# A change to a kernel

A Trainium2 kernel in raw Bass. Each change is traced through the code before it is run; then its result is given, and at the end why.

## The inputs

From the reference program:

~~~python
kernel_name = 'mk_xattn_ffn_d2_seqx_r8_66b887'
~~~

The reference program's inputs, by name, type and shape:

~~~text
x: float32 [4, 256, 512]
ctx_4096: float32 [4, 1601, 512]
L0_xattn_Wq: float32 [512, 512]
L0_xattn_bq: float32 [512]
L0_xattn_Wk: float32 [512, 512]
L0_xattn_bk: float32 [512]
L0_ffn_w_up: float32 [2048, 512]
L0_ffn_w_down: float32 [512, 2048]
L1_xattn_Wq: float32 [512, 4096]
L1_xattn_Wk: float32 [512, 512]
L1_xattn_Wv: float32 [512, 512]
L1_xattn_Wo: float32 [4096, 512]
L1_ffn_base_W: float32 [512, 512]
L1_ffn_gate_W: float32 [28, 512]
L1_ffn_lora_A: float32 [28, 8, 512]
L1_ffn_lora_B: float32 [28, 512, 8]
~~~

## The kernel

This version passes the check below. Parts that the changes do not touch are left out, as marked.

~~~python
import concourse.bass as bass
from concourse import mybir
from contextlib import ExitStack
import math
fp32 = mybir.dt.float32
fp16 = mybir.dt.float16
bf16 = mybir.dt.bfloat16
u32 = mybir.dt.uint32
ALU = mybir.AluOpType
ACT = mybir.ActivationFunctionType
AX = mybir.AxisListType
NB = 4
NTOK = 256
QT = NTOK // 128
NT = NB * QT
D = 512
DC = D // 128
NC = 1601
KT0 = -(-NC // 128)
# ... lines 20 to 26 stand in the diff
NK = NTOK + NC
KT1 = -(-NK // 128)
NCP = NC + NC % 2
NKP = NTOK + NCP
NE, RANK, TOPK_SCALE = 28, 8, 2.0
NR = NE * RANK
EPS = 1e-5
MAGIC = 1.5 * 2.0 ** 23
SX = 64.0
SW = 1024.0
SQ = 512.0
# ... lines 38 to 41 left out
CUT_TILES = [range(4 * j, min(4 * j + 4, KT0)) for j in range(len(CUT0))]
# ... lines 43 to 46 left out
class Chain:
    def __init__(self, eng, sem, base=0):
        self.eng, self.sem, self.base, self.n = eng, sem, base, 0
    def __call__(self, ins):
        self.n += 1
        ins.then_inc(self.sem, 1)
        self.eng.wait_ge(self.sem, self.base + self.n)
# ... lines 54 to 56 left out
def layer_norm_stats(nc, dve, chain, K, stats, s_var, s_pow, moments):
    mv, ve, yh = stats
    for n in moments:
        last = row_moments(nc, K, n)
    if moments:
        chain(last)
    for n in range(NT):
        last = nc.vector.bn_aggr(mv[:, n, :], K["st"][:, n, :])
    chain(last)
    nc.vector.tensor_scalar(ve[:, :], mv[:, :, 1], EPS, None, ALU.add).then_inc(s_var, 1)
    dve.wait_ge(s_var, 1)
    dve.wait_ge(s_pow, 1)
    chain(nc.vector.tensor_tensor(yh[:, 1, :], yh[:, 0, :], yh[:, 0, :], ALU.mult))
    chain(nc.vector.tensor_tensor(yh[:, 1, :], yh[:, 1, :], ve[:, :], ALU.mult))
    chain(nc.vector.tensor_scalar(yh[:, 1, :], yh[:, 1, :], -0.5, 1.5, ALU.mult, ALU.add))
    nc.vector.tensor_tensor(yh[:, 2, :], yh[:, 0, :], yh[:, 1, :], ALU.mult).then_inc(s_var, 1)
    dve.wait_ge(s_var, 2)
def stats_tiles(sb, tag):
    return sb("mv" + tag, [128, NT, 2], fp32), sb("ve" + tag, [128, NT], fp32), sb("yh" + tag, [128, 3, NT], fp32)
def build(nc, x, ctx4, Wq0, bq0, Wk0, bk0, Wup, Wdn, Wq1, Wk1, Wv1, Wo1, baseW, gateW, loraA, loraB, out):
    k_scr = nc.dram_tensor("k_scr", (NB, KVH, 128, 2 * NCP), fp16, kind="Internal").ap()
# ... lines 78 to 80 left out
    with ExitStack() as keep:
        def sbk(name, shape, dt):
            return keep.enter_context(nc.sbuf_tensor(name, shape, dt))
        ps = keep.enter_context(nc.psum_tensor("ps", [128, 8, 512], fp32))
        K = {
            "id32": sbk("id32", [128, 128], fp32),
            "id16": sbk("id16", [128, 128], fp16),
            "x": sbk("x_all", [128, NT, D], fp32),
            "wk": sbk("wk_split", [128, 2, DC, 512], fp16),
            "wv": sbk("wv_split", [128, 2, DC, 512], fp16),
# ... lines 91 to 94 left out
        with ExitStack() as a:
            M = {
                "m": a.enter_context(nc.sbuf_tensor("m_split", [128, 2, DC, 512], fp16)),
# ... lines 98 to 133 stand in the diff
        sp.wait_ge(ready, b * KT0 + t1)
        sp.dma_start_transpose(M["ctT"][:, s, t0:t1].rearrange("p t c n -> p (t c) n"),
                               M["nat"][:, s, t0:t1, :].rearrange("p t d -> p (t d)")).then_inc(M["turned"][j], 16)
# ... lines 137 to 140 left out
def normalised_tokens(nc, K, M, b):
    mv, _, yh = M["stats"]
    for q in range(QT):
        nc.vector.tensor_scalar(M["xln"][:, q, :], K["x"][:, bass.ds(b * QT + q, 1), :].rearrange("p a d -> p (a d)"),
                                mv[:, bass.ds(b * QT + q, 1), 0:1].rearrange("p a c -> p (a c)"),
# ... lines 146 to 155 stand in the diff
        def sb(name, shape, dt):
            return c.enter_context(nc.sbuf_tensor(name, shape, dt))
        def sem(name):
            return c.enter_context(nc.semaphore(name))
        raw = sb("w_raw", [128, 3, DC, 512], fp32)
# ... lines 161 to 163 left out
        s_w = [sem(f"p_w{i}") for i in range(3)]
        s_var, s_pow, s_ch = sem("p_var"), sem("p_pow"), sem("p_ch")
        s_b, s_xin, s_id, s_hi, s_lo, s_m, s_mh, s_ml, s_col, s_wb = (
            sem(n) for n in ("p_b", "p_x", "p_id", "p_hi", "p_lo", "p_m", "p_mh", "p_ml", "p_col", "p_wb"))
        block = c.enter_context(nc.Block())
        weights = (Wq0, Wk0, Wk1)
        @block.sync
# ... lines 171 to 177 stand in the diff
        def _(pool):
            nc.gpsimd.memset(M["nat"][64:128, :, KT0 - 1, :], 0.0).then_inc(s_id, 1)
            pool.wait_ge(s_id, 1)
# ... lines 181 to 187 stand in the diff
            pool.wait_ge(s_var, 1)
            nc.gpsimd.tensor_tensor(M["stats"][2][:, 0, :], M["stats"][1][:, :], K["mhalf"][:, :], ALU.pow).then_inc(s_pow, 1)
        @block.scalar
        def _(act):
            act.dma_start(bcol[:, 0, :], bq0.rearrange("(c p) -> p c", p=128), allow_slow_non_contiguous=True).then_inc(s_b, 16)
            act.dma_start(bcol[:, 1, :], bk0.rearrange("(c p) -> p c", p=128), allow_slow_non_contiguous=True).then_inc(s_b, 16)
            def weight_hi(i):
                dst = (spl[:, 0, 0], spl[:, 1, 0], K["wk"][:, 0])[i]
                act.wait_ge(s_w[i], 16)
                nc.scalar.activation(dst, raw[:, i], ACT.Copy, scale=SW).then_inc(s_hi, 1)
# ... lines 198 to 216 left out
        def _(dve):
            def weight_lo(i):
                hi, lo = ((spl[:, 0, 0], spl[:, 0, 1]), (spl[:, 1, 0], spl[:, 1, 1]),
# ... lines 220 to 251 left out
        def _(pe):
# ... lines 253 to 268 left out
def attention0(nc, ps, K, M, ctx4, Wq1, Wo1, Wup, Wdn, k_scr, v_scr, wq_scr, wo_scr):
    with ExitStack() as c:
        def sb(name, shape, dt):
            return c.enter_context(nc.sbuf_tensor(name, shape, dt))
# ... lines 273 to 288 stand in the diff
        rs = sb("rs0", [128, QT, 4], fp32)
        TB, PB = 4, 6
        NG = -(-KT0 // 4)
# ... lines 292 to 297 left out
        p_order += [("v", kt) for kt in range(KT0)]
        pj = {name: n for n, name in enumerate(p_order)}
        PJ = len(pj)
# ... lines 301 to 318 stand in the diff
        block = c.enter_context(nc.Block())
        def tbank(n):
            return ps[:, TB + n % 2, :]
        def pbank(n):
            return ps[:, PB + n % 2, :]
        rows = context_rows
# ... lines 325 to 334 left out
        def piece(b, i):
            if i < 8:
                return Wq1[i // 2 * 128:(i // 2 + 1) * 128, bass.ds(b * 1024 + i % 2 * 512, 512)], wq_scr[bass.ds(b, 1), i]
# ... lines 338 to 364 stand in the diff
                value_stores(b, 3, *VPARTS[3])
            def value_stores(b, k, t0, t1):
# ... lines 367 to 392 stand in the diff
                act.wait_ge(w_lo, b * NP + i + 1)
# ... lines 394 to 403 left out
            def exps(b, q, some):
                if some[0] == 0:
                    act.wait_ge(bias_ready, b * QT + q + 1)
                for j in some:
                    o, w = CUT0[j]
                    nc.scalar.activation(prob[:, o:o + w], ps[:, j, 0:w], ACT.Exp, bias=mx[:, q, 6:7],
                                         scale=1.0 / (SQ * SX), accum_out=rs[:, q, j:j + 1]).then_inc(s_free, 1)
            def keys_hi(b, h, some=range(4)):
                if some[0] == 0:
                    act.wait_ge(k_stored[h % 2], 16 * (2 * b + h // 2 + 1))
                for j in some:
                    o, w = CUT0[j]
                    act.wait_ge(p_ready, p_at(b, "k", h, j))
                    nc.scalar.activation(kst[:, h % 2, 0, o:o + w], pbank(pj["k", h, j])[:, 0:w], ACT.Copy,
                                         scale=1.0 / SW).then_inc(p_hi, 1)
# ... lines 419 to 426 left out
            def query(b, i):
                n = pj["q", i]
                act.wait_ge(p_ready, p_at(b, "q", i))
                nc.scalar.activation(q32[:, i, :], pbank(n)[:, 0:NTOK], ACT.Identity, bias=M["qb"][:, i:i + 1],
                                     scale=SQ / math.sqrt(D) / (SX * SW)).then_inc(p_free[n % 2], 1)
# ... lines 432 to 435 left out
            def batch(b, more):
# ... lines 437 to 439 left out
                for q in range(QT):
                    act.wait_ge(t_ready, t_at(b, "ln", q))
                    nc.scalar.activation(xT[:, 0, :, q * 128:(q + 1) * 128],
                                         tbank(tj["ln", q]).rearrange("p (c n) -> p c n", c=DC), ACT.Copy,
                                         scale=SX).then_inc(t_hi, 1)
# ... lines 445 to 473 left out
                    weights_hi(b, 8 + g)
# ... lines 475 to 484 stand in the diff
                        if kt % 4 == 0:
                            act.wait_ge(M["loaded"][kt // 4], b * 16 + 32)
                        natural_hi(nc, M, kt)
            act.wait_ge(M["wv_loaded"], 16)
            nc.scalar.activation(K["wv"][:, 0], M["wv_raw"][:, :, :], ACT.Copy, scale=SW).then_inc(wv_hi, 1)
# ... lines 490 to 493 left out
        def _(dve):
            def lo(dst, src, scale, hi, done):
                nc.vector.scalar_tensor_tensor(dst, src, scale, hi, ALU.mult, ALU.subtract).then_inc(done, 1)
# ... lines 497 to 506 left out
            def keys_lo(b, h, some=range(4)):
# ... lines 508 to 512 left out
                if j == 3:
                    dve.wait_ge(p_free[n % 2], b * (PJ // 2) + n // 2 + 2)
                    dve.sem_inc(k_staged, 1)
            def probs_lo(b, q, groups=range(NG)):
                for g in groups:
                    t = min(4, KT0 - 4 * g)
                    n, r = tj["p", q, g], rows(4 * g)
                    dve.wait_ge(t_hi, t_hi_at(b, "p", q, g))
                    lo(pT[0:r, 1, 4 * g:4 * g + t, :].rearrange("p t n -> p (t n)"), tbank(n)[0:r, 0:t * 128], SP_,
                       pT[0:r, 0, 4 * g:4 * g + t, :].rearrange("p t n -> p (t n)"), t_free[n % 2])
# ... lines 523 to 537 stand in the diff
                chain(nc.vector.reciprocal(mx[:, q, 7:8], mx[:, q, 7:8]))
                chain(nc.vector.tensor_scalar(mx[:, q, 7:8], mx[:, q, 7:8], 1.0 / (SP_ * SX), None, ALU.mult))
            def attended(b, q):
# ... lines 541 to 543 left out
                nc.vector.scalar_tensor_tensor(xs, pbank(n), mx[:, q, 7:8], xs, ALU.mult,
                                               ALU.add).then_inc(p_free[n % 2], 1)
                dve.wait_ge(p_free[n % 2], b * (PJ // 2) + n // 2 + 2)
                row_moments(nc, K, b * QT + q)
# ... lines 548 to 554 stand in the diff
                for q in range(QT):
                    n = tj["ln", q]
                    dve.wait_ge(t_hi, t_hi_at(b, "ln", q))
                    lo(xT[:, 1, :, q * 128:(q + 1) * 128], tbank(n).rearrange("p (c n) -> p c n", c=DC), SX,
                       xT[:, 0, :, q * 128:(q + 1) * 128], t_free[n % 2])
# ... lines 560 to 577 stand in the diff
                weights_lo(b, 3)
# ... lines 579 to 609 stand in the diff
                    if kt in [t1 for _, t1 in VPARTS]:
# ... lines 611 to 618 stand in the diff
                dve.wait_ge(p_free[n % 2], b * (PJ // 2) + n // 2 + 2)
                dve.sem_inc(v_staged, 1)
                assert chain.n == CH, chain.n
# ... lines 622 to 630 stand in the diff
                pe.sem_inc(s, 1)
            pe.sem_inc(s_free, 4)
# ... lines 633 to 678 left out
            def query(b, i):
                out = p_take(b, "q", i)
                for j in range(DC):
# ... lines 682 to 688 stand in the diff
                    pe.wait_ge(xln_ready, b * QT + q + 1)
                    out = t_take(b, "ln", q)
                    for i in range(DC):
                        last = nc.tensor.transpose(out[:, i * 128:(i + 1) * 128], xln[:, q, i * 128:(i + 1) * 128],
# ... lines 693 to 706 left out
                for q in range(QT):
# ... lines 708 to 713 stand in the diff
                pe.wait_ge(q_lo, (b + 1) * DC)
# ... lines 715 to 729 left out
                for kt in range(KT0):
                    r = rows(kt)
                    out = p_take(b, "v", kt)
                    for i in range(DC):
# ... lines 734 to 839 stand in the diff
        hT = sb("h_intT", [128, FC, 128], bf16)
        xln = sb("xlnf", [128, QT, D], fp32)
        xq = sb("xq", [128, QT, D], bf16)
        xqT = sb("xqT", [128, QT, DC, 128], bf16)
# ... lines 844 to 846 left out
        (chain_s, xq_ready, xt_ready, xt_done, up_ready, relu_done,
         hb_ready, ht_ready, ht_done, dn_ready, dn_done, unit_ready) = (sem(n) for n in (
             "chain", "xq_ready", "xt_ready", "xt_done", "up_ready", "relu_done",
             "hb_ready", "ht_ready", "ht_done", "dn_ready", "dn_done", "unit_ready"))
# ... lines 851 to 858 stand in the diff
            pe.sem_inc(relu_done, 4)
            def turn_tokens(n, q):
                pe.wait_ge(xq_ready, n + 1)
                pe.wait_ge(xt_done, n + 1)
                for i in range(DC):
                    last = nc.tensor.transpose(ps[:, 6, 0:256].bitcast(bf16)[:, i * 128:(i + 1) * 128],
                                               xq[:, q, i * 128:(i + 1) * 128], id_b[:, :])
                last.then_inc(xt_ready, 1)
            def up(n, q):
                pe.wait_ge(xt_done, n + 2)
# ... lines 869 to 875 stand in the diff
                pe.wait_ge(hb_ready, n + 1)
# ... lines 877 to 903 left out
        def _(act):
# ... lines 905 to 934 left out
        def _(dve):
# ... lines 936 to 970 left out
            def result(n, q):
                dve.wait_ge(dn_ready, n + 1)
                nc.vector.scalar_tensor_tensor(xs(n), ps[:, 7, :], sh[:, q, 2:3], xs(n), ALU.mult,
                                               ALU.add).then_inc(dn_done, 1)
            def body(b, more):
# ... lines 976 to 982 left out
                if more:
# ... lines 984 to 989 stand in the diff
            quantised_hidden(0, 0, chain, first=True)
            with dve.Fori(0, NB - 1) as b:
                body(b, True)
            body(NB - 1, False)
def attention1(nc, ps, K, k_scr, v_scr, wq_scr, wo_scr):
# ... lines 995 to 1002 left out
    with ExitStack() as c:
        def sb(name, shape, dt):
            return c.enter_context(nc.sbuf_tensor(name, shape, dt))
        def sem(name):
            return c.enter_context(nc.semaphore("c_" + name))
# ... lines 1008 to 1047 left out
        block = c.enter_context(nc.Block())
# ... lines 1049 to 1093 left out
        def _(pool):
            nc.gpsimd.memset(hl[:, :, :, NK:NKA], 0.0).then_inc(consts, 1)
# ... lines 1096 to 1336 left out
def layer_norm_turned(nc, ps, K, xT, scale, tag, loads):
    with ExitStack() as c:
        def sb(name, shape, dt):
            return c.enter_context(nc.sbuf_tensor(name + tag, shape, dt))
        def sem(name):
            return c.enter_context(nc.semaphore(tag + "n_" + name))
        xln = sb("xlnn", [128, NT, D], fp32)
        stats = stats_tiles(sb, "n")
        mv, ve, yh = stats
        var_ready, pow_ready, chain_s, xln_ready, t_ready, t_hi, t_lo = (
            sem(n) for n in ("var_ready", "pow_ready", "chain", "xln_ready", "t_ready", "t_hi", "t_lo"))
        block = c.enter_context(nc.Block())
        @block.sync
        def _(sp):
            loads(sp)
        @block.gpsimd
        def _(pool):
            pool.wait_ge(var_ready, 1)
            nc.gpsimd.tensor_tensor(yh[:, 0, :], ve[:, :], K["mhalf"][:, :], ALU.pow).then_inc(pow_ready, 1)
        @block.vector
        def _(dve):
            def low(n):
                dve.wait_ge(t_hi, n + 1)
                nc.vector.scalar_tensor_tensor(xT[:, 1, :, n * 128:(n + 1) * 128],
                                               ps[:, n % 4, :].rearrange("p (c n) -> p c n", c=DC), scale,
                                               xT[:, 0, :, n * 128:(n + 1) * 128], ALU.mult,
                                               ALU.subtract).then_inc(t_lo, 1)
            layer_norm_stats(nc, dve, Chain(dve, chain_s), K, stats, var_ready, pow_ready, range(NT))
            for n in range(NT):
                nc.vector.tensor_scalar(xln[:, n, :], K["x"][:, n, :], mv[:, n, 0:1], yh[:, 2, n:n + 1],
                                        ALU.subtract, ALU.mult).then_inc(xln_ready, 1)
                if n >= 3:
                    low(n - 3)
            for n in range(NT - 3, NT):
                low(n)
        @block.tensor
        def _(pe):
            for n in range(NT):
                pe.wait_ge(xln_ready, n + 1)
                if n >= 4:
                    pe.wait_ge(t_lo, n - 3)
                for i in range(DC):
                    last = nc.tensor.transpose(ps[:, n % 4, i * 128:(i + 1) * 128],
                                               xln[:, n, i * 128:(i + 1) * 128], K["id32"][:, :])
                last.then_inc(t_ready, 1)
        @block.scalar
        def _(act):
            for n in range(NT):
                act.wait_ge(t_ready, n + 1)
                nc.scalar.activation(xT[:, 0, :, n * 128:(n + 1) * 128],
                                     ps[:, n % 4, :].rearrange("p (c n) -> p c n", c=DC), ACT.Copy,
                                     scale=scale).then_inc(t_hi, 1)
# ... lines 1389 to 1392 left out
        def sb(name, shape, dt):
            return c.enter_context(nc.sbuf_tensor(name, shape, dt))
        def sem(name):
            return c.enter_context(nc.semaphore("d_" + name))
# ... lines 1397 to 1413 left out
        loaded = [sem(f"loaded{i}") for i in range(4)]
# ... lines 1415 to 1428 left out
        block = c.enter_context(nc.Block())
# ... lines 1430 to 1437 left out
        def _(sp):
            for n in range(NT):
                sp.wait_ge(y_free, n + 1)
                sp.dma_start(out[n // QT, (n % QT) * 128:(n % QT + 1) * 128, :], y[:, n % 2, :]).then_inc(stored[n % 2], 16)
            for s in stored:
                sp.wait_ge(s, 16 * NT // 2)
        @block.gpsimd
        def _(pool):
            nc.gpsimd.iota(iota[:, :], pattern=[[1, NE]], base=0, channel_multiplier=0,
                           allow_small_or_imprecise_dtypes=True).then_inc(iota_s, 1)
# ... lines 1448 to 1509 left out
        def _(act):
            for n, (dst, w, r) in enumerate(prep):
                act.wait_ge(w_ready, n + 1)
                nc.scalar.activation(dst[0], ps[0:r, n % 4, 0:w], ACT.Copy, scale=SW).then_inc(w_hi, 1)
            def exp_gap(n):
                act.wait_ge(top_s, n + 1)
                nc.scalar.activation(tf[:, n % 2, 3:4], tf[:, n % 2, 2:3], ACT.Exp).then_inc(ex_ready, 1)
            exp_gap(0)
            for n in range(NT):
                act.wait_ge(ht_ready, n + 1)
                nc.scalar.activation(hgT[:, n % 2, 0], ps[0:HR, n % 2, 0:256].rearrange("p (r n) -> p r n", r=2),
                                     ACT.Copy, scale=SX).then_inc(ht_hi, 1)
                if n + 1 < NT:
                    exp_gap(n + 1)
# ... lines 1524 to 1589 left out
~~~

## The check

Each version is built for the chip and then run in the instruction-level simulator with its race detector on. The run must end, and the outputs must be finite and agree with the reference within bounds. A version can fail by a data race, a semaphore race, a deadlock, NaN or inf, wrong values, a read of memory that it has not written, or a refusal by the build. The simulator fills memory that was never written with NaN and refuses most reads of bytes that still belong to an earlier tile. The race detector takes semaphore waits and drains, with what follows from them, as order. Queue order serves between TensorE's matmuls and transposes, except in the row-tile case below; on another engine it does not order a compute instruction's write after an earlier compute instruction's read, whatever the distance. It also counts as data races, when nothing orders them, two engines on one PSUM bank and 32-partition quadrant, reads included; two matmuls from different row tiles of one tiling mode into one bank and quadrant; and two Pool instructions in which different Q7 cores both read or both write the same 16 partitions, the cores being counted from each operand's start partition. A wait on an engine's compute instruction covers its earlier compute instructions. Most reads of SBUF or PSUM bytes last written under another tensor's name are refused, padding included.

## Change 1, to the kernel above

~~~diff
--- before.py
+++ after.py
@@ -20,7 +20,8 @@
 REST = NC - (KT0 - 1) * 128
 F = 2048
 FC = F // 128
-NFP = F // 128
+NFP = F * D // (128 * 1024)
+CTX_SLOTS = 8
 KVH = 4
 GRP = 8
 HD = 128
@@ -98,36 +99,45 @@
                 "qb": a.enter_context(nc.sbuf_tensor("q_bias", [128, DC], fp32)),
                 "wb": a.enter_context(nc.sbuf_tensor("wb_split", [128, 2, DC], fp16)),
                 "c0": a.enter_context(nc.sbuf_tensor("c0", [128, 1], fp32)),
-                "ctx": a.enter_context(nc.sbuf_tensor("ctx_raw", [128, KT0, D], fp32)),
+                "ctx": a.enter_context(nc.sbuf_tensor("ctx_raw", [128, CTX_SLOTS, D], fp32)),
+                "prob": a.enter_context(nc.sbuf_tensor("prob0", [128, NC], fp32)),
+                "upT": a.enter_context(nc.sbuf_tensor("up_T", [128, FC, DC, 128], bf16)),
+                "tot": a.enter_context(nc.sbuf_tensor("tot", [128, 2, 6], fp32)),
+                "ones": a.enter_context(nc.sbuf_tensor("ones", [128, 1], fp32)),
                 "nat": a.enter_context(nc.sbuf_tensor("ctx_nat", [128, 2, KT0, D], fp16)),
                 "ctT": a.enter_context(nc.sbuf_tensor("ctx_T", [128, 2, KT0, DC, 128], fp16)),
                 "loaded": [a.enter_context(nc.semaphore(f"ctx_loaded{j}")) for j in range(len(CUT0))],
                 "turned": [a.enter_context(nc.semaphore(f"ctx_turned{j}")) for j in range(len(CUT0))],
                 "wv_raw": a.enter_context(nc.sbuf_tensor("wv_raw", [128, DC, 512], fp32)),
                 "wv_loaded": a.enter_context(nc.semaphore("wv_loaded")),
-                "xln": a.enter_context(nc.sbuf_tensor("xln0", [128, QT, D], fp32)),
                 "xln_ready": a.enter_context(nc.semaphore("xln_ready")),
                 "nat_hi": a.enter_context(nc.semaphore("nat_hi")),
                 "nat_lo": a.enter_context(nc.semaphore("nat_lo")),
                 "stats": stats_tiles(lambda name, shape, dt: a.enter_context(nc.sbuf_tensor(name, shape, dt)), "0"),
             }
+            M["xln"] = M["prob"][:, 0:QT * D].rearrange("p (q d) -> p q d", q=QT)
+            M["dnT"] = M["ctx"][:, :, :].rearrange("p t d -> p (t d)").bitcast(bf16).rearrange("p (f n) -> p f n", f=FC)
             prepare(nc, ps, K, M, x, ctx4, Wq0, bq0, Wk0, bk0, Wk1, Wv1)
             attention0(nc, ps, K, M, ctx4, Wq1, Wo1, Wup, Wdn, k_scr, v_scr, wq_scr, wo_scr)
-        ffn0(nc, ps, K, Wup, Wdn)
+            ffn0(nc, ps, K, M)
         attention1(nc, ps, K, k_scr, v_scr, wq_scr, wo_scr)
         ffn1(nc, ps, K, baseW, gateW, loraA, loraB, out)
 def context_rows(kt):
     return 128 if kt < KT0 - 1 else REST
-def load_context(sp, M, ctx4, b):
-    for j, tiles in enumerate(CUT_TILES):
-        if j < len(CUT_TILES) - 1:
-            sp.dma_start(M["ctx"][:, tiles[0]:tiles[-1] + 1, :],
-                         ctx4[b:b + 1, tiles[0] * 128:(tiles[-1] + 1) * 128, :].rearrange("a (t p) d -> p (a t) d", p=128)
-                         ).then_inc(M["loaded"][j], 16)
-        else:
-            sp.dma_start(M["ctx"][0:REST, KT0 - 1, :],
-                         ctx4[b:b + 1, (KT0 - 1) * 128:NC, :].rearrange("a p d -> p (a d)")
-                         ).then_inc(M["loaded"][j], 16)
+def load_context(sp, M, ctx4, b, j):
+    t0, t1 = CUT_TILES[j][0], CUT_TILES[j][-1] + 1
+    if j < len(CUT_TILES) - 1:
+        sp.dma_start(M["ctx"][:, t0 % CTX_SLOTS:t0 % CTX_SLOTS + 4, :],
+                     ctx4[b:b + 1, t0 * 128:t1 * 128, :].rearrange("a (t p) d -> p (a t) d", p=128)
+                     ).then_inc(M["loaded"][j], 16)
+    else:
+        sp.dma_start(M["ctx"][0:REST, t0 % CTX_SLOTS, :],
+                     ctx4[b:b + 1, t0 * 128:NC, :].rearrange("a p d -> p (a d)")
+                     ).then_inc(M["loaded"][j], 16)
+def load_context_rest(sp, M, ctx4, b):
+    for j in (2, 3):
+        sp.wait_ge(M["nat_lo"], b * KT0 + CUT_TILES[j - 2][-1] + 1)
+        load_context(sp, M, ctx4, b, j)
 def turn_context(sp, M, b, j):
     t0, t1 = CUT_TILES[j][0], CUT_TILES[j][-1] + 1
     for s, ready in enumerate((M["nat_hi"], M["nat_lo"])):
@@ -146,10 +156,10 @@
                                 yh[:, 2, bass.ds(b * QT + q, 1)], ALU.subtract, ALU.mult).then_inc(M["xln_ready"], 1)
 def natural_hi(nc, M, kt):
     r = context_rows(kt)
-    nc.scalar.activation(M["nat"][0:r, 0, kt, :], M["ctx"][0:r, kt, :], ACT.Copy, scale=SX).then_inc(M["nat_hi"], 1)
+    nc.scalar.activation(M["nat"][0:r, 0, kt, :], M["ctx"][0:r, kt % CTX_SLOTS, :], ACT.Copy, scale=SX).then_inc(M["nat_hi"], 1)
 def natural_lo(nc, M, kt):
     r = context_rows(kt)
-    nc.vector.scalar_tensor_tensor(M["nat"][0:r, 1, kt, :], M["ctx"][0:r, kt, :], SX, M["nat"][0:r, 0, kt, :],
+    nc.vector.scalar_tensor_tensor(M["nat"][0:r, 1, kt, :], M["ctx"][0:r, kt % CTX_SLOTS, :], SX, M["nat"][0:r, 0, kt, :],
                                    ALU.mult, ALU.subtract).then_inc(M["nat_lo"], 1)
 def prepare(nc, ps, K, M, x, ctx4, Wq0, bq0, Wk0, bk0, Wk1, Wv1):
     with ExitStack() as c:
@@ -171,7 +181,9 @@
         def _(sp):
             for i in range(2):
                 sp.dma_start(raw[:, i], weights[i].rearrange("(c p) n -> p c n", p=128)).then_inc(s_w[i], 16)
-            load_context(sp, M, ctx4, 0)
+            for j in range(2):
+                load_context(sp, M, ctx4, 0, j)
+            load_context_rest(sp, M, ctx4, 0)
             for j in range(2):
                 turn_context(sp, M, 0, j)
         @block.gpsimd
@@ -181,7 +193,8 @@
             nc.gpsimd.memset(K["id32"][:, :], 0.0).then_inc(s_id, 1)
             nc.gpsimd.memset(K["id16"][:, :], 0.0).then_inc(s_id, 1)
             nc.gpsimd.memset(K["mhalf"][:, :], -0.5).then_inc(s_id, 1)
-            pool.wait_ge(s_id, 4)
+            nc.gpsimd.memset(M["ones"][:, :], 1.0).then_inc(s_id, 1)
+            pool.wait_ge(s_id, 5)
             for m in (K["id32"], K["id16"]):
                 nc.gpsimd.affine_select(out=m[:, :], in_=m[:, :], compare_op=ALU.not_equal, fill=1.0, base=0,
                                         pattern=[[-1, 128]], channel_multiplier=1).then_inc(s_id, 1)
@@ -273,16 +286,18 @@
         def sem(name):
             return c.enter_context(nc.semaphore("a_" + name))
         nat, ctT, xln, xln_ready = M["nat"], M["ctT"], M["xln"], M["xln_ready"]
-        prob = sb("prob0", [128, NC], fp32)
+        prob, upT, dnT, tot = M["prob"], M["upT"], M["dnT"], M["tot"]
+        q32 = M["prob"][:, 0:DC * NTOK].rearrange("p (c n) -> p c n", c=DC)
         pT = sb("probT0", [128, 2, KT0, 128], fp16)
         kst = sb("k_stage", [128, 2, 2, NCP], fp16)
-        vst = sb("v_stage", [128, KVH, KT0, 2, HD], fp16)
+        vst = sb("v_stage", [128, 2, KVH, 4, 2, HD], fp16)
         xT = sb("xT0", [128, 2, DC, NTOK], fp16)
-        q32 = sb("q32", [128, DC, NTOK], fp32)
         qT = sb("qT0", [128, 2, DC, NTOK], fp16)
         wraw = sb("wp_raw", [128, 2, 512], fp32)
         wspl = sb("wp_spl", [128, 2, 2, 512], fp16)
-        fraw = sb("fp_raw", [128, 2, 512], fp32)
+        fraw = sb("fp_raw", [128, 2, 1024], fp32)
+        fgt = sb("fp_less", [128, 1024], bf16)
+        tern = sb("fp_tern", [128, 2, 1024], bf16)
         mv, _, yh = M["stats"]
         cc = sb("cc0", [128, QT], fp32)
         mx = sb("mx0", [128, QT, 8], fp32)
@@ -301,18 +316,19 @@
         assert TJ % 2 == 0 and PJ % 2 == 0
         t_split = [x for x in t_order if x[0] in ("ln", "p")]
         p_split = [x for x in p_order if x[0] in ("k", "v")]
-        assert NFP == NB * KVH
         VPARTS = [(0, 4), (4, 8), (8, KT0 - 1), (KT0 - 1, KT0)]
         NP = 16
         CH = 3 * QT + 3 * QT
-        f_loaded, f_clamped, f_summed = sem("f_loaded"), sem("f_clamped"), sem("f_summed")
+        f_loaded = [sem(f"f_loaded{i}") for i in range(2)]
+        f_half, f_used, f_total, f_totalled = sem("f_half"), sem("f_used"), sem("f_total"), sem("f_totalled")
+        f_turned = [sem(f"f_turned{i}") for i in range(2)]
         t_ready, t_hi, t_free = sem("t_ready"), sem("t_hi"), [sem(f"t_free{i}") for i in range(2)]
         p_ready, p_hi, p_free = sem("p_ready"), sem("p_hi"), [sem(f"p_free{i}") for i in range(2)]
         chain_s = sem("chain")
         q_hi, q_lo = sem("q_hi"), sem("q_lo")
         s_ready, s_free, bias_ready = sem("s_ready"), sem("s_free"), sem("bias_ready")
         k_staged, v_staged = sem("k_staged"), sem("v_staged")
-        k_stored, v_stored = [sem(f"k_stored{i}") for i in range(2)], sem("v_stored")
+        k_stored, v_stored = ([sem(f"{n}_stored{i}") for i in range(2)] for n in "kv")
         wv_hi, wv_lo = sem("wv_hi"), sem("wv_lo")
         w_hi, w_lo, padded = sem("w_hi"), sem("w_lo"), sem("padded")
         w_loaded, w_stored = [sem(f"w_loaded{i}") for i in range(2)], [sem(f"w_stored{i}") for i in range(2)]
@@ -338,27 +354,60 @@
             return Wo1[bass.ds(b * 1024 + (i - 8) * 128, 128), :], wo_scr[bass.ds(b, 1), i - 8]
         @block.sync
         def _(sp):
-            def ffn_pieces(n):
-                if n:
-                    sp.wait_ge(f_summed, 2 * n)
-                sp.dma_start(fraw[:, 0, :], Wup[n * 128:(n + 1) * 128, :]).then_inc(f_loaded, 16)
-                sp.dma_start(fraw[:, 1, :], Wdn.rearrange("h (q n) -> (h q) n", n=512)[n * 128:(n + 1) * 128, :]
-                             ).then_inc(f_loaded, 16)
+            def ffn_piece(b, n):
+                m = b * NFP + n
+                if m >= 2:
+                    sp.wait_ge(f_used, m - 1)
+                if b % 2 == 0:
+                    w = Wup[n * 256:(n + 1) * 256, :].rearrange("(a p) d -> p a d", p=128)
+                else:
+                    w = Wdn[n // 2 * 128:(n // 2 + 1) * 128, n % 2 * 1024:(n % 2 + 1) * 1024].rearrange(
+                        "p (a d) -> p a d", a=2)
+                sp.dma_start(fraw[:, n % 2].rearrange("p (a d) -> p a d", a=2), w).then_inc(f_loaded[n % 2], 16)
+            def turn_piece(b, n):
+                sp.wait_ge(f_used, b * NFP + n + 1)
+                if b % 2 == 0:
+                    dst = upT[:, 2 * n:2 * n + 2].rearrange("p a c n -> p (a c) n")
+                else:
+                    dst = dnT[:, n % 2 * 8:n % 2 * 8 + 8, n // 2 * 128:(n // 2 + 1) * 128]
+                sp.dma_start_transpose(dst, tern[:, n % 2]).then_inc(f_turned[n % 2], 16)
+            def ffn_weights(b, n):
+                if b >= 2:
+                    turn_piece(b, n)
+                if n + 2 < NFP:
+                    ffn_piece(b, n + 2)
+            def key_store(b, h):
+                sp.wait_ge(k_staged, b * KVH + h + 1)
+                sp.dma_start(k_scr[b, h], kst[:, h % 2].rearrange("p s n -> p (s n)")).then_inc(k_stored[h % 2], 16)
             def batch(b):
                 if b == 0:
                     for n in (2, 3):
                         turn_context(sp, M, 0, n)
                 if b < NB - 1:
-                    sp.wait_ge(M["nat_lo"], (b + 1) * KT0)
-                    load_context(sp, M, ctx4, b + 1)
-                for h in range(KVH):
-                    sp.wait_ge(k_staged, b * KVH + h + 1)
-                    sp.dma_start(k_scr[b, h], kst[:, h % 2].rearrange("p s n -> p (s n)")).then_inc(k_stored[h % 2], 16)
-                    ffn_pieces(b * KVH + h)
+                    for j in range(2):
+                        sp.wait_ge(M["nat_lo"], b * KT0 + (KT0 if j == 0 else CUT_TILES[1][-1] + 1))
+                        load_context(sp, M, ctx4, b + 1, j)
+                ffn_piece(b, 0)
+                ffn_piece(b, 1)
+                ffn_weights(b, 0)
+                ffn_weights(b, 1)
+                key_store(b, 0)
+                key_store(b, 1)
+                ffn_weights(b, 2)
+                key_store(b, 2)
+                ffn_weights(b, 3)
+                ffn_weights(b, 4)
+                key_store(b, 3)
+                ffn_weights(b, 5)
+                ffn_weights(b, 6)
+                ffn_weights(b, 7)
                 for kt in range(KT0):
                     if kt in (5, 9):
                         value_stores(b, kt // 9, *VPARTS[kt // 9])
                     if b < NB - 1 and (kt % 4 == 3 or kt == KT0 - 1):
+                        if kt < KT0 - 1 and kt // 4 < 2:
+                            sp.wait_ge(M["nat_lo"], (b + 1) * KT0 + CUT_TILES[kt // 4][-1] + 1)
+                            load_context(sp, M, ctx4, b + 1, kt // 4 + 2)
                         sp.wait_ge(p_ready, p_at(b, "v", kt))
                         turn_context(sp, M, b + 1, kt // 4)
                 value_stores(b, 2, *VPARTS[2])
@@ -367,26 +416,27 @@
                 sp.wait_ge(v_staged, b * len(VPARTS) + k + 1)
                 for h in range(KVH):
                     sp.dma_start(v_scr[b, h, :, t0 * 2 * HD:t1 * 2 * HD],
-                                 vst[:, h, t0:t1].rearrange("p t s n -> p (t s n)")).then_inc(v_stored, 16)
+                                 vst[:, k % 2, h, 0:t1 - t0].rearrange("p t s n -> p (t s n)")).then_inc(v_stored[k % 2], 16)
             for b in range(NB):
                 batch(b)
             for s in k_stored:
                 sp.wait_ge(s, 16 * (2 * NB + 1))
-            sp.wait_ge(v_stored, 64 * KVH * (NB + 1))
+            for s in v_stored:
+                sp.wait_ge(s, 32 * KVH * (NB + 1))
             for s in w_stored:
                 sp.wait_ge(s, 16 * (NP // 2 * NB + 1))
         @block.gpsimd
         def _(pool):
             nc.gpsimd.memset(kst[:, :, :, NC - 1:NCP], 0.0).then_inc(padded, 1)
-            nc.gpsimd.memset(vst[:, :, KT0 - 1], 0.0).then_inc(padded, 1)
         @block.scalar
         def _(act):
             for s in k_stored:
                 act.sem_inc(s, 16)
-            act.sem_inc(v_stored, 64 * KVH)
+            for s in v_stored:
+                act.sem_inc(s, 32 * KVH)
             for s in w_stored:
                 act.sem_inc(s, 16)
-            act.wait_ge(padded, 2)
+            act.wait_ge(padded, 1)
             def load_piece(b, i):
                 act.dma_start(wraw[:, i % 2, :], piece(b, i)[0]).then_inc(w_loaded[i % 2], 16)
             def store_piece(b, i):
@@ -475,10 +525,11 @@
                 for i in range(12, NP):
                     weights_hi(b, i)
                 store_piece(b, NP - 1)
-                act.wait_ge(v_stored, 64 * KVH * (b + 1))
                 for kt in range(KT0):
+                    if kt % 4 == 0:
+                        act.wait_ge(v_stored[kt // 4 % 2], 32 * KVH * (b + 1) + (kt // 8) * 16 * KVH)
                     act.wait_ge(p_ready, p_at(b, "v", kt))
-                    nc.scalar.activation(vst[0:rows(kt), :, kt, 1, :],
+                    nc.scalar.activation(vst[0:rows(kt), kt // 4 % 2, :, kt % 4, 1, :],
                                          pbank(pj["v", kt])[0:rows(kt), :].rearrange("p (h n) -> p h n", h=KVH),
                                          ACT.Copy, scale=1.0 / SW).then_inc(p_hi, 1)
                     if more:
@@ -523,15 +574,38 @@
             def weights_lo(b, i):
                 dve.wait_ge(w_hi, b * NP + i + 1)
                 lo(wspl[:, i % 2, 1, :], wraw[:, i % 2, :], SW, wspl[:, i % 2, 0, :], w_lo)
-            def magnitudes(b, h):
-                n = b * KVH + h
-                dve.wait_ge(f_loaded, 32 * n + 32)
+            def magnitudes(b, n):
+                dve.wait_ge(f_loaded[n % 2], b * (NFP // 2 * 16) + n // 2 * 16 + 16)
+                nc.vector.tensor_scalar(fraw[:, n % 2, :], fraw[:, n % 2, :], 1.0, -1.0, ALU.min, ALU.max).then_inc(f_half, 1)
+                dve.wait_ge(f_half, b * NFP + n + 1)
+                nc.vector.tensor_reduce(K["part"][:, bass.ds(b, 1), n:n + 1].rearrange("p a n -> p (a n)"), fraw[:, n % 2, :],
+                                        AX.X, ALU.add, apply_absolute_value=True).then_inc(f_used, 1)
+            def totals():
+                dve.wait_ge(f_used, 2 * NFP)
                 for i in range(2):
-                    nc.vector.tensor_scalar(fraw[:, i, :], fraw[:, i, :], 1.0, -1.0, ALU.min, ALU.max).then_inc(f_clamped, 1)
+                    last = nc.vector.reduce_sum(tot[:, i, 0:1], K["part"][:, i, :], AX.X)
+                last.then_inc(f_total, 1)
+            def thresholds(bank):
                 for i in range(2):
-                    dve.wait_ge(f_clamped, 2 * n + i + 1)
-                    nc.vector.tensor_reduce(K["part"][:, i, bass.ds(n, 1)], fraw[:, i, :], AX.X, ALU.add,
-                                            apply_absolute_value=True).then_inc(f_summed, 1)
+                    last = nc.vector.tensor_scalar(tot[:, i, 1:2], bank[:, 4 + i:5 + i], 1.0 / (F * D), EPS, ALU.mult, ALU.add)
+                last.then_inc(f_totalled, 1)
+                dve.wait_ge(f_totalled, 1)
+                for i in range(2):
+                    nc.vector.tensor_scalar(tot[:, i, 2:3], tot[:, i, 1:2], 0.5, None, ALU.mult)
+                    last = nc.vector.tensor_scalar(tot[:, i, 3:4], tot[:, i, 1:2], -0.5, None, ALU.mult)
+                last.then_inc(f_totalled, 1)
+                dve.wait_ge(f_totalled, 2)
+            def ternary(b, n):
+                i = b % 2
+                dve.wait_ge(f_loaded[n % 2], b * (NFP // 2 * 16) + n // 2 * 16 + 16)
+                if (b, n) > (2, 0):
+                    dve.wait_ge(f_used, b * NFP + n)
+                nc.vector.tensor_scalar(fgt[:, :], fraw[:, n % 2, :], tot[:, i, 3:4], None, ALU.is_lt).then_inc(f_half, 1)
+                dve.wait_ge(f_half, b * NFP + n + 1)
+                if (b, n) >= (2, 2):
+                    dve.wait_ge(f_turned[n % 2], (b - 2) * (NFP // 2 * 16) + n // 2 * 16)
+                nc.vector.scalar_tensor_tensor(tern[:, n % 2, :], fraw[:, n % 2, :], tot[:, i, 2:3], fgt[:, :],
+                                               ALU.is_gt, ALU.subtract).then_inc(f_used, 1)
             def row_sum(b, q, chain):
                 dve.wait_ge(s_free, 4 * (b * QT + q + 1) + 4)
                 chain(nc.vector.reduce_sum(mx[:, q, 7:8], rs[:, q, :], AX.X))
@@ -548,7 +622,9 @@
             def query_lo(b, i):
                 dve.wait_ge(q_hi, b * DC + i + 1)
                 nc.vector.tensor_tensor(qT[:, 1, i, :], q32[:, i, :], qT[:, 0, i, :], ALU.subtract).then_inc(q_lo, 1)
-            def batch(b, more):
+            def batch(b, more, ffn, sums=False):
+                if sums:
+                    totals()
                 chain = Chain(dve, chain_s, b * CH)
                 keys_lo(b, 0, (0,))
                 keys_lo(b, 1, (0,))
@@ -560,18 +636,27 @@
                 keys_lo(b, 0, (1,))
                 keys_lo(b, 1, (1,))
                 weights_lo(b, 0)
+                if not sums:
+                    ffn(b, 0)
                 for i in range(DC):
                     query_lo(b, i)
                     if i == 1:
                         keys_lo(b, 0, (2,))
                         keys_lo(b, 1, (2,))
                         weights_lo(b, 1)
+                if not sums:
+                    ffn(b, 1)
                 n = pj["c", 0]
                 dve.wait_ge(p_ready, p_at(b, "c", 0))
+                if sums:
+                    thresholds(pbank(n))
                 nc.vector.tensor_scalar(cc[:, :], pbank(n)[:, 0:QT], SQ / math.sqrt(D) / SX, M["c0"][:, 0:1],
                                         ALU.mult, ALU.add).then_inc(p_free[n % 2], 1)
                 keys_lo(b, 0, (3,))
                 keys_lo(b, 1, (3,))
+                if sums:
+                    ffn(b, 0)
+                    ffn(b, 1)
                 maximum(b, 0, 0)
                 weights_lo(b, 2)
                 maximum(b, 0, 1)
@@ -579,31 +664,37 @@
                 maximum(b, 0, 2)
                 bias(b, 0, 2, chain)
                 keys_lo(b, 2, (1, 2, 3))
-                magnitudes(b, 0)
+                ffn(b, 2)
                 for g in range(NG):
                     if g < NG - 1:
                         maximum(b, 1, g)
                     probs_lo(b, 0, (g,))
                     weights_lo(b, 4 + g)
+                    if g == 1:
+                        ffn(b, 3)
                 row_sum(b, 0, chain)
                 bias(b, 1, 3, chain)
                 keys_lo(b, 3, (1, 2, 3))
+                ffn(b, 4)
                 for g in range(NG):
                     probs_lo(b, 1, (g,))
                     weights_lo(b, 8 + g)
                 attended(b, 0)
+                ffn(b, 5)
                 weights_lo(b, 12)
-                magnitudes(b, 1)
                 weights_lo(b, 13)
                 row_sum(b, 1, chain)
+                ffn(b, 6)
                 weights_lo(b, 14)
                 weights_lo(b, 15)
                 attended(b, 1)
+                ffn(b, 7)
                 for kt in range(KT0):
                     n, r = pj["v", kt], rows(kt)
                     dve.wait_ge(p_hi, p_hi_at(b, "v", kt))
-                    lo(vst[0:r, :, kt, 0, :], pbank(n)[0:r, :].rearrange("p (h n) -> p h n", h=KVH), 1.0 / SW,
-                       vst[0:r, :, kt, 1, :], p_free[n % 2])
+                    v = vst[0:r, kt // 4 % 2, :, kt % 4]
+                    lo(v[:, :, 0, :], pbank(n)[0:r, :].rearrange("p (h n) -> p h n", h=KVH), 1.0 / SW,
+                       v[:, :, 1, :], p_free[n % 2])
                     if more:
                         dve.wait_ge(M["nat_hi"], b * KT0 + KT0 + kt + 1)
                         natural_lo(nc, M, kt)
@@ -611,8 +702,6 @@
                         m = pj["v", kt - 1]
                         dve.wait_ge(p_free[m % 2], b * (PJ // 2) + m // 2 + 2)
                         dve.sem_inc(v_staged, 1)
-                    if kt in (5, 9):
-                        magnitudes(b, 2 + kt // 9)
                     if kt == 10 and more:
                         normalised_tokens(nc, K, M, b + 1)
                 n = pj["v", KT0 - 1]
@@ -622,9 +711,10 @@
             dve.wait_ge(wv_hi, 1)
             lo(K["wv"][:, 1].rearrange("p c n -> p (c n)"), M["wv_raw"][:, :, :].rearrange("p c n -> p (c n)"), SW,
                K["wv"][:, 0].rearrange("p c n -> p (c n)"), wv_lo)
-            with dve.Fori(0, NB - 1) as b:
-                batch(b, True)
-            batch(NB - 1, False)
+            with dve.Fori(0, 2) as b:
+                batch(b, True, magnitudes)
+            batch(2, True, ternary, sums=True)
+            batch(NB - 1, False, ternary)
         @block.tensor
         def _(pe):
             for s in t_free + p_free:
@@ -682,7 +772,7 @@
                     last = mm3(nc, out[:, 0:NTOK], [M["m"][:, s, j, i * 128:(i + 1) * 128] for s in range(2)],
                                [xT[:, s, j, :] for s in range(2)], j == 0, j == DC - 1)
                 last.then_inc(p_ready, 1)
-            with pe.Fori(0, NB) as b:
+            def batch(b, sums=False):
                 keys(b, 0, (0,))
                 keys(b, 1, (0,))
                 for q in range(QT):
@@ -708,6 +798,10 @@
                     for j in range(DC):
                         last = mm3(nc, out[:, q:q + 1], [xT[:, s, j, q * 128:(q + 1) * 128] for s in range(2)],
                                    [M["wb"][:, s, j:j + 1] for s in range(2)], j == 0, j == DC - 1)
+                if sums:
+                    pe.wait_ge(f_total, 1)
+                    last = nc.tensor.matmul(out[:, 4:6], M["ones"][:, 0:1].to_broadcast([128, 128]),
+                                            tot[:, :, 0:1].rearrange("p a c -> p (a c)"), start=True, stop=True)
                 last.then_inc(p_ready, 1)
                 keys(b, 0, (3,))
                 keys(b, 1, (3,))
@@ -734,106 +828,21 @@
                         last = mm3(nc, out[0:r, :], [ctT[:, s, kt, i, 0:r] for s in range(2)],
                                    [K["wv"][:, s, i, :] for s in range(2)], i == 0, i == DC - 1)
                     last.then_inc(p_ready, 1)
-def ffn0(nc, ps, K, Wup, Wdn):
+            with pe.Fori(0, 2) as b:
+                batch(b)
+            batch(2, sums=True)
+            batch(NB - 1)
+def ffn0(nc, ps, K, M):
     with ExitStack() as c:
         def sb(name, shape, dt):
             return c.enter_context(nc.sbuf_tensor(name, shape, dt))
         def sem(name):
             return c.enter_context(nc.semaphore("f_" + name))
-        upT = sb("up_T", [128, DC, F], bf16)
-        dnT = sb("down_T", [128, FC, D], bf16)
+        upT, dnT, tot = M["upT"], M["dnT"], M["tot"]
         id_b = sb("id_b", [128, 128], bf16)
-        ones = sb("ones", [128, 128], fp32)
-        tot = sb("tot", [128, 2, 6], fp32)
         stats = stats_tiles(sb, "f")
         mv, ve, yh = stats
-        var_ready, pow_ready, stats_s = sem("var_ready"), sem("pow_ready"), sem("stats")
-        with ExitStack() as w:
-            NWT = F * D // 128 // 2048
-            raw = w.enter_context(nc.sbuf_tensor("ffn_raw", [128, 2, NWT, 2048], fp32))
-            gt = w.enter_context(nc.sbuf_tensor("ffn_gt", [128, 2, 2048], bf16))
-            tern = w.enter_context(nc.sbuf_tensor("ffn_tern", [128, 2, NWT, 2048], bf16))
-            def semw(name):
-                return w.enter_context(nc.semaphore("fw_" + name))
-            loaded = [[semw(f"loaded{i}_{t}") for t in range(NWT)] for i in range(2)]
-            ones_s, sum_s, tot_s, tern_s, tr_s, ev_s, ch_s, idb_s = (
-                semw(n) for n in ("ones", "sum", "tot", "tern", "tr", "ev", "ch", "idb"))
-            block = w.enter_context(nc.Block())
-            @block.sync
-            def _(sp):
-                for t in range(NWT):
-                    sp.dma_start(raw[:, 0, t, :].rearrange("p (a n) -> p a n", a=4),
-                                 Wup[t * 512:(t + 1) * 512, :].rearrange("(a p) n -> p a n", p=128)
-                                 ).then_inc(loaded[0][t], 16)
-                for t in range(NWT):
-                    sp.dma_start(raw[:, 1, t, :], Wdn[t * 128:(t + 1) * 128, :]).then_inc(loaded[1][t], 16)
-            @block.gpsimd
-            def _(pool):
-                nc.gpsimd.memset(ones[:, :], 1.0).then_inc(ones_s, 1)
-                nc.gpsimd.tensor_copy(id_b[:, :], K["id16"][:, :]).then_inc(idb_s, 1)
-                pool.wait_ge(var_ready, 1)
-                nc.gpsimd.tensor_tensor(yh[:, 0, :], ve[:, :], K["mhalf"][:, :], ALU.pow).then_inc(pow_ready, 1)
-            @block.vector
-            def _(dve):
-                chain = Chain(dve, ch_s)
-                for i in range(2):
-                    nc.vector.reduce_sum(tot[:, i, 0:1], K["part"][:, i, :], AX.X).then_inc(sum_s, 1)
-                layer_norm_stats(nc, dve, Chain(dve, stats_s), K, stats, var_ready, pow_ready,
-                                 ())
-                for i in range(2):
-                    dve.wait_ge(tot_s, i + 1)
-                    chain(nc.vector.tensor_scalar(tot[:, i, 1:2], ps[:, 6 + i, 0:1], 1.0 / (F * D), EPS, ALU.mult, ALU.add))
-                    nc.vector.tensor_scalar(tot[:, i, 2:3], tot[:, i, 1:2], 0.5, None, ALU.mult)
-                    chain(nc.vector.tensor_scalar(tot[:, i, 3:4], tot[:, i, 1:2], -0.5, None, ALU.mult))
-                    for t in range(NWT):
-                        dve.wait_ge(loaded[i][t], 16)
-                        chain(nc.vector.tensor_scalar(gt[:, t % 2, :], raw[:, i, t, :], tot[:, i, 2:3], None, ALU.is_gt))
-                        nc.vector.scalar_tensor_tensor(tern[:, i, t, :], raw[:, i, t, :], tot[:, i, 3:4], gt[:, t % 2, :],
-                                                       ALU.is_lt, ALU.subtract).then_inc(tern_s, 1)
-            @block.tensor
-            def _(pe):
-                pe.wait_ge(ones_s, 1)
-                for i in range(2):
-                    pe.wait_ge(sum_s, i + 1)
-                    nc.tensor.matmul(ps[:, 6 + i, 0:1], ones[:, :], tot[:, i, 0:1], start=True, stop=True).then_inc(tot_s, 1)
-                pe.wait_ge(idb_s, 1)
-                n = 0
-                for t in range(NWT):
-                    pe.wait_ge(tern_s, t + 1)
-                    for i in range(DC):
-                        if n >= 4:
-                            pe.wait_ge(ev_s, n - 3)
-                        for a in range(4):
-                            last = nc.tensor.transpose(ps[:, n % 4, 0:256].bitcast(bf16)[:, a * 128:(a + 1) * 128],
-                                                       tern[:, 0, t, a * 512 + i * 128:a * 512 + (i + 1) * 128], id_b[:, :])
-                        last.then_inc(tr_s, 1)
-                        n += 1
-                for t in range(NWT):
-                    pe.wait_ge(tern_s, NWT + t + 1)
-                    for i in range(FC // 4):
-                        pe.wait_ge(ev_s, n - 3)
-                        for a in range(4):
-                            f = 4 * i + a
-                            last = nc.tensor.transpose(ps[:, n % 4, 0:256].bitcast(bf16)[:, a * 128:(a + 1) * 128],
-                                                       tern[:, 1, t, f * 128:(f + 1) * 128], id_b[:, :])
-                        last.then_inc(tr_s, 1)
-                        n += 1
-            @block.scalar
-            def _(act):
-                n = 0
-                for t in range(NWT):
-                    for i in range(DC):
-                        act.wait_ge(tr_s, n + 1)
-                        nc.scalar.activation(upT[:, i, t * 512:(t + 1) * 512], ps[:, n % 4, 0:256].bitcast(bf16),
-                                             ACT.Copy, scale=-1.0).then_inc(ev_s, 1)
-                        n += 1
-                for t in range(NWT):
-                    for i in range(FC // 4):
-                        act.wait_ge(tr_s, n + 1)
-                        nc.scalar.activation(dnT[:, 4 * i:4 * i + 4, t * 128:(t + 1) * 128],
-                                             ps[:, n % 4, 0:256].bitcast(bf16).rearrange("p (f n) -> p f n", f=4),
-                                             ACT.Copy, scale=-1.0).then_inc(ev_s, 1)
-                        n += 1
+        var_ready, pow_ready, stats_s, idb_s = sem("var_ready"), sem("pow_ready"), sem("stats"), sem("idb")
         hr = sb("h_relu", [128, QT, F], fp32)
         hq = sb("h32", [128, F], fp32)
         hb = sb("h_int", [128, QT, F], bf16)
@@ -851,8 +860,14 @@
         CHX, CHH = 1 + QT * 5, 5
         CHF = CHX + QT * CHH
         block = c.enter_context(nc.Block())
+        @block.gpsimd
+        def _(pool):
+            nc.gpsimd.tensor_copy(id_b[:, :], K["id16"][:, :]).then_inc(idb_s, 1)
+            pool.wait_ge(var_ready, 1)
+            nc.gpsimd.tensor_tensor(yh[:, 0, :], ve[:, :], K["mhalf"][:, :], ALU.pow).then_inc(pow_ready, 1)
         @block.tensor
         def _(pe):
+            pe.wait_ge(idb_s, 1)
             pe.sem_inc(xt_done, 1)
             pe.sem_inc(dn_done, 1)
             pe.sem_inc(ht_done, 2)
@@ -869,7 +884,7 @@
                 for j in range(4):
                     pe.wait_ge(relu_done, 4 * n + j + 1)
                     for i in range(DC):
-                        last = nc.tensor.matmul(ps[:, j, :], xqT[:, q, i, :], upT[:, i, j * 512:(j + 1) * 512],
+                        last = nc.tensor.matmul(ps[:, j, :].rearrange("p (t n) -> p t n", n=128), xqT[:, q, i, :], upT[:, 4 * j:4 * j + 4, i, :],
                                                 start=(i == 0), stop=(i == DC - 1))
                     last.then_inc(up_ready, 1)
             def down(n, q):
@@ -984,6 +999,7 @@
                     quantised_hidden(b * QT + 2, 0, chain)
                 result(b * QT + 1, 1)
                 assert chain.n == (CHF if more else CHH), chain.n
+            layer_norm_stats(nc, dve, Chain(dve, stats_s), K, stats, var_ready, pow_ready, ())
             chain = Chain(dve, chain_s)
             quantised_tokens(0, chain)
             unit_of(1)
~~~

### Trace

1. Hunks in order.
- Constants: `NFP` becomes 2048*512/131072 = 8; `CTX_SLOTS = 8`.
- M: `ctx_raw` shrinks to 8 slots; `prob0`, `up_T`, `tot`, `ones` enter M; `xln` becomes a view of `prob0`, `dnT` a bf16 view of `ctx_raw`; `ffn0` runs inside M's scope.
- `load_context` goes per cut, and `load_context_rest` waits on `nat_lo`; `natural_hi/lo` index `kt % CTX_SLOTS`.
- prepare: SP load order, and a memset of `ones` with a count of 5.
- attention0 buffers: `q32` a view of `prob0`; `vst` two slots of four tiles; `fraw` 1024 wide; `fgt` and `tern` new.
- Semaphores: `f_loaded[2]`, `f_half`, `f_used`, `f_total`, `f_totalled`, `f_turned[2]`, `v_stored[2]`.
- SP: pieces and transposes of ternary weights; two-slot value stores; final waits.
- Pool: vst memset removed. ACT: v waits. DVE: magnitudes, totals, thresholds, ternary. PE: a totals matmul into the "c" bank.
- ffn0: its weight block is removed; id_b, statistics and the up-matmul's rhs are adapted.

2. Context ring. KT0 = 13, so tiles 0-3 and 8-11 use slots 0-3, and 4-7 and 12 use slots 4-7 and 4. Does a load overwrite a slot still being read? Cut 2 waits `nat_lo` 4 and cut 3 waits 8, in prepare and (plus 13(b+1)) in the batch. Cut 0 of b+1 waits 13(b+1); cut 1 asks only for 8, but the same SP stream has already waited for 13, covering tile 12 in slot 4. ACT's reads follow through DVE's `wait_ge(M["nat_hi"], ...)` in the batch. Prepare's naturals lie in left-out lines. Closed as far as printed.

3. Value ring. Preset is 128 per slot; a batch adds two parts x 4 x 16 = 128. At b=0, kt=0 waits slot 0 >= 128; kt=4 slot 1 >= 128; kt=8 slot 0 >= 192, which only part 0 can supply since part 2 is staged later; kt=12 slot 1 >= 192. SP stores part 0 at kt=5 and part 1 at kt=9; DVE stages them at kt=4 and kt=8. SP's kt=7 wait for `nat_lo` 13(b+1)+8 needs tiles through 7, loaded from cuts 0 and 1. ACT's natural 8 needs cut 2, issued at SP kt=3. No cycle. Final: `32 * KVH * (NB + 1)` = 640 = 128*5. Closed.

4. Removed zero padding. Tile 12 sits in slot 1, index 0, 65 rows. Rows 65-127 were written by tile 4 in the same batch under `v_stage`, so they are finite, not NaN. Do they reach results? attention1 zeroes `hl[:, :, :, NK:NKA]`, which suggests zero weight there; its use is left out. No failure shown.

5. Aliases in `prob0`. `xln` and `q32` both occupy columns 0-1023. PE transposes xln before its query matmuls; ACT writes q32 after `p_ready` for the query, covering those transposes. exps overwrite q32 only after `bias_ready`, which DVE raises after `query_lo`, which itself waited for `q_hi`. At kt=10 DVE writes the next xln; its earlier `probs_lo` waits for `t_hi`, hence for PE's reads. The alias holds.

6. SP pieces. Piece m waits `f_used` m-1, so piece m-2 is consumed: m=2 waits 1, m=17 waits 16, m=31 waits 30. Loads: `f_loaded[n%2]` wants 64b + 16(n//2) + 16, four per slot and batch. Does SP hang? In batch 2 `ffn_weights(2,0)` waits 17, reached by DVE's `ffn(b, 0)` after the first two keys are complete, with no key store needed in between. `key_store` 0 and 1 then precede `ffn_weights(2,2)`, whose DVE partner comes after `keys_lo(b, 2, ...)`. Piece 4 is issued at `ffn_weights(b,2)`, piece 7 at (b,5), each before its use. No cycle.

7. Magnitudes and totals. `part` is filled at [b, n] for b 0-1, n 0-7; its shape is left out. `totals` waits `f_used` 16. PE waits `f_total`, then writes `out[:, 4:6]` with start=True in the "c" bank after columns 0-1 are complete. The Trainium skill's PSUM page states that first_mm clears bits, not data, so columns 0-1 survive. Both operands are fp32 and in SBUF; `ones` was memset in prepare. DVE's threshold chain waits `f_totalled` 1 and 2 before dependent reads. Closed.

8. Ternary. (w > T/2) - (w < -T/2) is the right sign without the old scale -1. `fgt` is rewritten only after `f_used` of the previous piece. `tern` (2,2) waits `f_turned[0]` 16, (3,0) waits 64, (3,7) waits 64+48 = 112 on slot 1. Up layout: upT[p, 2n+a, c, r] = Wup[(2n+a)128+r, 128c+p], and the matmul reads `upT[:, 4 * j:4 * j + 4, i, :]` as four 128-column groups: right. Down layout: dnT[p, f, d] = Wdn[d, 128f+p], the old layout. dnT's first write in batch 3 waits for an `f_used` later than all natural_lo, so ctx reads are over.

9. Who waits for the last transposes? Each `f_turned` slot gets 4 x 16 in batch 2 and 4 x 16 in batch 3: 128 at the end. The highest waits are (3,6) and (3,7), both 112, and those count pieces (3,0)-(3,5). Batch 2's 64 is covered at (3,0) and (3,1), so upT is safe. Pieces (3,6) and (3,7) are transposed by SP into `dnT[:, 0:8, 384:512]` and `dnT[:, 8:16, 384:512]`, after `f_used` 31 and 32.

10. Does something else order them? SP's tail reads `for s in k_stored`, `for s in v_stored`, `for s in w_stored`; `f_turned` is absent. It is a new local name, so unchanged left-out lines cannot wait on it, and ffn0 gets only M. After the transposes SP issues value stores on its own queue and waits for them. Could those stand in? The skill's DMA page says completion is not FIFO per issuing engine and that only the transfer's own completion semaphore orders a dependent access. The engines' block end is not a wait on that DMA either; earlier code waits for its final stores explicitly before leaving.

11. The reader: ffn0's `down` on PE consumes dnT = M["dnT"] including columns 384-511. The TensorE wait chain there (`relu_done`, `ht_done`, `idb_s`) starts from engine work, none of it following the last two `f_turned` increments. The write by SP's DMA and the read by PE thus have no order, on any schedule, although the long value phase probably lets the data land in time.

12. Space. attention0 nets about -2 KiB. ffn0 now holds M: about 108 KiB in M, 34 in K, 45 of its own printed tensors, near 188 of 208 KiB usable; not within 5 KiB on the printed lines. ffn0's statistics now run in the one DVE block with Pool's pow, paired by `var_ready` and `pow_ready`. No stop.

13. Weighing. Rings, aliases, counts and layouts hold. The one fault found is the missing completion wait for the two final down-weight transposes, leaving their writes to `ctx_raw` unordered with ffn0's matmul reads. The forecast is a data race on dnT; the remaining doubt is whether the block's end or the later awaited stores on the SP queue are credited as order.

Verdict before the run: it fails with a data race (chance of passing: 30 in 100).

### Result

The version passed the check.

## Why change 1 passed

A near version failed with a data race:

~~~text
RaceCondition: Single-core race (core 0)
WRITE(fp_less) without proper synchronization with prior op READ(fp_less) which is DVE instruction #306, but this WRITE is only synchronized with DVE instructions through #305.
[cut]
~~~

From that version to this one:

~~~diff
--- before.py
+++ after.py
@@ -582,4 +582,5 @@
                                         AX.X, ALU.add, apply_absolute_value=True).then_inc(f_used, 1)
             def totals():
+                dve.wait_ge(f_used, 2 * NFP)
                 for i in range(2):
                     last = nc.vector.reduce_sum(tot[:, i, 0:1], K["part"][:, i, :], AX.X)
@@ -598,4 +599,6 @@
                 i = b % 2
                 dve.wait_ge(f_loaded[n % 2], b * (NFP // 2 * 16) + n // 2 * 16 + 16)
+                if (b, n) > (2, 0):
+                    dve.wait_ge(f_used, b * NFP + n)
                 nc.vector.tensor_scalar(fgt[:, :], fraw[:, n % 2, :], tot[:, i, 3:4], None, ALU.is_lt).then_inc(f_half, 1)
                 dve.wait_ge(f_half, b * NFP + n + 1)
~~~

The easiest place to break is the single buffer `fp_less`. Each `ternary` call writes `fgt`, and its `scalar_tensor_tensor` then reads it. The next call writes the same bytes. The rule, from the check's text, is that on DVE queue order does not order a write after an earlier read.

At (2,1), which directly follows (2,0) on DVE, the other waits do not cover that read. Piece m is loaded after `sp.wait_ge(f_used, m - 1)`, which reaches only piece m-2, and `f_half` counts only the `tensor_scalar` that wrote `fgt`. Hence the guard `dve.wait_ge(f_used, b * NFP + n)`: at (2,1) it asks for 17, sixteen from `magnitudes` and one from (2,0); at (3,7) it asks for 31. The increment sits on the last reader, so the wait covers it. (2,0) needs none, as nothing read `fgt` before.

Without this wait the near version was refused: the write to `fp_less` was ordered only through #305, while the read was #306. Likely #305 is the previous piece's `tensor_scalar` and #306 its `scalar_tensor_tensor`; the message does not name the lines.

The final dnT transposes precede awaited `value_stores` on the SP queue. Which order the simulator credits there is not shown, and the pass settles nothing about the chip.

The trace in hindsight. Step 10 went wrong. It asked whether the later `value_stores` could stand in for a wait on `f_turned` and cited the DMA page only for completion not being FIFO per issuing engine and for the transfer's own completion semaphore. The same DMA page says each participating engine's semaphore increment is a strongly ordered write that lands after every earlier write from that SDMA engine, across its queues.

The page's counterexample is a later k = 1 transfer. Here the stores move 128 partitions, so by the page's rule for k they use 16 engines, and SP's tail waits `sp.wait_ge(s, 32 * KVH * (NB + 1))` for them. Stores issued after both transposes therefore likely cover these. No such chip run is shown.

Step 11's "no order, on any schedule" fell with it. The forecast in step 13 rests on both. Step 10's remark that the block's end is no wait on that DMA may stand, but it misses that SP's tail waits come before that end; whether the end carries them to PE in `ffn0` is not printed. Step 9's counts are right. Step 8 closed the real risk correctly, but in one short sentence, without quoting the `f_used` wait or showing why `f_half` and `f_loaded` fall short.

To carry over. When one scratch tile is reused by successive pieces on DVE, check that a wait or an explicit drain covers its last reader, not only its writer. Before calling an unawaited DMA unordered, check whether a later awaited transfer on the same queue uses all 16 engines, since the DMA page orders each engine's increment after its earlier writes.
